# Decoder layer: grouped-query attention, cross-attention and a 4-bit gated feed-forward

A Trainium2 kernel in Tile, and a series of changes to it. Each change is traced through the code, then its result is given.

The kernel normalises eight [128, 512] blocks, then runs causal attention over 64 steps, one per key-value group and block, in 16 units of four steps; `att_s`, `att_t`, `att_v` and `att_o` form one step, and `proj_piece` projects the next unit's queries, keys and values meanwhile. fp32 operands are split into high and low F32R halves, so that in `mm3` three matmuls stand for one, and ScalarE, VectorE and GpSimd share the splits and the softmax. The 4-bit weights are unpacked to int8 between attention steps; cross-attention and the gated feed-forward follow, the latter as chains of matmuls rescaled in PSUM between groups. SBUF pools sit on two sides, and each tag has a fixed number of slots. The scheduler orders the work from the tiles' reads and writes and the edges that `issue_after` adds, and a tile takes its slot at its first write.

## The inputs

The reference program's inputs, by name, type and shape:

~~~text
x: float32 [8, 128, 512]
ctx_4096: float32 [8, 128, 512]
L0_attn_w_q: float32 [512, 4096]
L0_attn_w_k: float32 [512, 1024]
L0_attn_w_v: float32 [512, 1024]
L0_attn_w_o: float32 [4096, 512]
L0_ffn_gate_qweight: int32 [64, 1376]
L0_ffn_gate_scales: float16 [4, 1376]
L0_ffn_gate_zeros: int32 [4, 172]
L0_ffn_up_qweight: int32 [64, 1376]
L0_ffn_up_scales: float16 [4, 1376]
L0_ffn_up_zeros: int32 [4, 172]
L0_ffn_down_qweight: int32 [172, 512]
L0_ffn_down_scales: float16 [11, 512]
L0_ffn_down_zeros: int32 [11, 64]
~~~

## The kernel

This version passes the check below.

~~~python
from contextlib import ExitStack
import concourse.bass as bass
import concourse.tile as tile
from concourse import mybir
from concourse.masks import make_identity
from concourse._compat import with_exitstack
F32 = mybir.dt.float32
F32R = mybir.dt.float32r
F16 = mybir.dt.float16
BF16 = mybir.dt.bfloat16
I32 = mybir.dt.int32
I8 = mybir.dt.int8
AF = mybir.ActivationFunctionType
ALU = mybir.AluOpType
PSUM = bass.MemoryType.PSUM
P = 128
B = 8
H = 512
KT = 4
NG = 8
GH = 4
NH = 32
HB = 4
TH = 512
INTER = 1376
NFT = 11
EPS = 1e-5
SCALE = 128 ** -0.5
BIG = 3.0e38
NEG = -1.0e37
TINY = 1.0e-20
PSCALE = 2.0**15
NF_POOL = {"g": (0, 1, 2, 3, 4, 9, 10), "u": (0, 1, 2, 3, 4)}
@with_exitstack
def tile_decoder(
    ctx: ExitStack,
    tc: tile.TileContext,
    x: bass.AP,
    cx: bass.AP,
    wq: bass.AP,
    wk: bass.AP,
    wv: bass.AP,
    wo: bass.AP,
    gq: bass.AP,
    gs: bass.AP,
    gz: bass.AP,
    uq: bass.AP,
    us: bass.AP,
    uz: bass.AP,
    dq: bass.AP,
    dsc: bass.AP,
    dz: bass.AP,
    out: bass.AP,
):
    nc = tc.nc
    def pool(name, bufs=1, **kw):
        return tc.alloc_tile_pool(name=name, bufs=bufs, **kw)
    const = pool("const")
    xres = pool("xres")
    small = pool("small", 4)
    nqp = pool("nq")
    ident = const.tile([P, P], F32, name="ident")
    make_identity(nc, ident)
    mask = const.tile([P, P], F32, name="mask")
    nc.gpsimd.memset(mask, 0.0)
    nc.gpsimd.affine_select(
        mask, mask, [[-1, P]], ALU.is_ge, NEG, base=0, channel_multiplier=1
    )
    mhalf = const.tile([P, 1], F32, name="mhalf")
    nc.vector.memset(mhalf, -0.5)
    sh = const.tile([P, 1], I32, name="sh")
    nc.gpsimd.iota(sh, [[0, 1]], base=0, channel_multiplier=1)
    nc.vector.tensor_scalar(sh, sh, 7, 2, ALU.bitwise_and, ALU.logical_shift_left)
    xr = [xres.tile([P, H], F32, name=f"xr{b}", tag=f"xr{b}") for b in range(B)]
    def split(hi, lo, src, lo_eng=None):
        a = nc.scalar.copy(hi, src)
        b = (lo_eng or nc.vector).tensor_tensor(lo, src, hi.bitcast(F32), ALU.subtract)
        return a, b
    def issue_after(later, earlier):
        tc.add_manual_dep(
            later.ins,
            earlier.ins.name,
            mybir.DependencyInfo(mybir.DependencyClass.NoSync, mybir.DependencyReason.DATA),
            reason="pace",
        )
    def mm3(ps, parts, start=True, stop=True):
        n = len(parts)
        for i, (lh, ll, rh, rl) in enumerate(parts):
            nc.tensor.matmul(ps, lh, rh, start=start and i == 0, stop=False)
            nc.tensor.matmul(ps, lh, rl, start=False, stop=False)
            nc.tensor.matmul(ps, ll, rh, start=False, stop=stop and i == n - 1)
    def layernorm(dst, src):
        st = small.tile([P, 6], F32, name="st", tag="st")
        mv = small.tile([P, 2], F32, name="mv", tag="mv")
        first = nc.vector.bn_stats(st, src)
        nc.vector.bn_aggr(mv, st)
        rs = small.tile([P, 1], F32, name="rs", tag="rs")
        nc.vector.tensor_scalar(rs, mv[:, 1:2], EPS, None, ALU.add)
        rstd = small.tile([P, 1], F32, name="rstd", tag="rstd")
        power = nc.gpsimd.tensor_tensor(rstd, rs, mhalf, ALU.pow)
        last = nc.vector.tensor_scalar(
            dst, src, mv[:, 0:1], rstd, ALU.subtract, ALU.mult
        )
        return first, power, last
    psum = pool("psum", space=PSUM)
    BANKS = {"j": 2, "s": 2, "t": 1, "a": 1, "o": 2}
    def bank(tag, shape, name):
        return psum.tile(shape, F32, name=name, tag=tag, bufs=BANKS[tag])
    wop = pool("wo", 8)
    work = pool("work", 2)
    vp = pool("v", 8)
    kp = pool("k", 2)
    qp = pool("q", 7)
    rawp = pool("raw", 3)
    hp = pool("hT", side="right")
    wqp = pool("wq", 5, side="right")
    wkp = pool("wk", 1, side="right")
    wvp = pool("wv", 1, side="right")
    deqp = pool("deq", 1, side="right")
    hT = [
        [hp.tile([P, KT, TH], F32R, name=f"hT{p}{h}", tag=f"hT{p}{h}") for h in range(2)]
        for p in "hl"
    ]
    def prep(wpool, shape, src, name, fetched=None):
        raw = fetched or fetch(shape, src)
        hi = wpool.tile(shape, F32R, name=name + "h", tag=name + "h")
        lo = wpool.tile(shape, F32R, name=name + "l", tag=name + "l")
        return (hi, lo), split(hi, lo, raw, nc.gpsimd)
    def fetch(shape, src):
        raw = rawp.tile(shape, F32, name="raw", tag="raw")
        nc.sync.dma_start(raw, src)
        return raw
    wq_t, wk_t, wv_t, wo_t = {}, {}, {}, {}
    q_t, k_t, v_t = {}, {}, {}
    def cols(w, h):
        return w[:, h * P : (h + 1) * P].rearrange("(kt p) d -> p kt d", p=P)
    def prep_wq(h, fetched=None):
        wq_t[h], ins = prep(wqp, [P, KT, P], cols(wq, h), "wq", fetched)
        return ins
    def prep_wk(g, fetched=None):
        wk_t[g], ins = prep(wkp, [P, KT, P], cols(wk, g), "wk", fetched)
        return ins
    def prep_wv(pr, i):
        wv_t[pr, i], _ = prep(
            wvp,
            [P, 2, 2 * P],
            wv[i * 2 * P : (i + 1) * 2 * P, pr * 2 * P : (pr + 1) * 2 * P].rearrange(
                "(kt p) d -> p kt d", p=P
            ),
            f"wv{i}",
        )
    def prep_wo(h):
        wo_t[h], _ = prep(wop, [P, H], wo[h * P : (h + 1) * P, :], "wo")
    def transpose4(src, tag):
        ps = bank(tag, [P, KT, P], "ps_x")
        for k in range(KT):
            nc.tensor.transpose(ps[:, k, :], src[:, k * P : (k + 1) * P], ident)
        return ps
    def load_h(b, tag="s"):
        half, bb = divmod(b, HB)
        h1 = work.tile([P, H], F32, name="h1", tag=tag, bufs=2 if tag in ("s", "pt") else 1)
        ln = layernorm(h1, xr[b])
        ps = transpose4(h1, "o")
        cs = slice(bb * P, (bb + 1) * P)
        return ln + split(hT[0][half][:, :, cs], hT[1][half][:, :, cs], ps)
    def proj(ps, w, half, cs):
        wh, wl = w
        mm3(
            ps,
            [
                (wh[:, k, :], wl[:, k, :], hT[0][half][:, k, cs], hT[1][half][:, k, cs])
                for k in range(KT)
            ],
        )
    def proj_q(g, half, j, pieces=(slice(0, TH),)):
        ps = bank("j", [P, TH], "ps_q")
        qh = qp.tile([P, TH], F32R, name="qh", tag="qh")
        ql = qp.tile([P, TH], F32R, name="ql", tag="ql")
        q_t[g, half, j] = qh, ql
        for cs in pieces:
            proj(ps[:, cs], wq_t[g * GH + j], half, cs)
            split(qh[:, cs], ql[:, cs], ps[:, cs])
            yield
    def proj_k(g, half, pieces=((0, HB),)):
        ps = bank("j", [P, HB, P], "ps_k")
        k2 = kp.tile([P, HB, 2, P], F32R, name="k2", tag="k2")
        k_t[g, half] = k2
        for b0, b1 in pieces:
            cs = slice(b0 * P, b1 * P)
            proj(ps[:, b0:b1, :].rearrange("p b t -> p (b t)"), wk_t[g], half, cs)
            split(k2[:, b0:b1, 0, :], k2[:, b0:b1, 1, :], ps[:, b0:b1, :])
            yield
    def proj_v(pr, b):
        half, bb = divmod(b, HB)
        cs = slice(bb * P, (bb + 1) * P)
        ps = bank("j", [P, 2 * P], "ps_v")
        parts = []
        for k in range(KT):
            wh, wl = wv_t[pr, k // 2]
            parts.append(
                (
                    hT[0][half][:, k, cs],
                    hT[1][half][:, k, cs],
                    wh[:, k % 2, :],
                    wl[:, k % 2, :],
                )
            )
        mm3(ps, parts)
        vh = vp.tile([P, 2 * P], F32R, name="vh", tag="vh")
        vl = vp.tile([P, 2 * P], F32R, name="vl", tag="vl")
        split(vh, vl, ps)
        v_t[pr, b] = vh, vl
    def softmax_rows(s, psums, nheads, masked, mul_eng, scale=None):
        negm = small.tile([P, nheads], F32, name="negm", tag="negm")
        sums = small.tile([P, nheads], F32, name="sums", tag="sums")
        rec = small.tile([P, nheads], F32, name="rec", tag="rec")
        j = 0
        for ps in psums:
            n = ps.shape[1]
            if masked:
                nc.vector.tensor_tensor(
                    s[:, j : j + n, :],
                    ps[:, :, P : 2 * P],
                    mask.unsqueeze(1).to_broadcast([P, n, P]),
                    ALU.add,
                )
            else:
                nc.scalar.copy(s[:, j : j + n, :], ps[:, :, P : 2 * P])
            for i in range(n):
                nc.vector.tensor_tensor_reduce(
                    s[:, j + i, :],
                    ps[:, i, 0:P],
                    s[:, j + i, :],
                    -SCALE,
                    BIG,
                    ALU.add,
                    ALU.min,
                    negm[:, j + i : j + i + 1],
                )
            j += n
        for i in range(nheads):
            nc.scalar.activation(
                s[:, i, :],
                s[:, i, :],
                AF.Exp,
                bias=negm[:, i : i + 1],
                scale=-1.0,
                accum_out=sums[:, i : i + 1],
            )
        nc.vector.reciprocal(rec, sums)
        if scale is not None:
            mul_eng.tensor_scalar(rec, rec, scale, None, ALU.mult)
        mul_eng.tensor_tensor(
            s, s, rec.unsqueeze(2).to_broadcast([P, nheads, P]), ALU.mult
        )
    def run(gen):
        for _ in gen:
            pass
    st_p = {}
    st_t = {}
    st_a = {}
    def att_s(g, b):
        half, bb = divmod(b, HB)
        k2 = k_t[g, half]
        cs = slice(bb * P, (bb + 1) * P)
        pss = []
        for jp in range(2):
            ps = bank("s", [P, 2, 2 * P], "ps_sc")
            for i in range(2):
                qh, ql = q_t[g, half, 2 * jp + i]
                rhs = k2[:, bb, :, :].rearrange("p a t -> p (a t)")
                nc.tensor.matmul(ps[:, i, :], qh[:, cs], rhs, start=True, stop=False)
                nc.tensor.matmul(ps[:, i, :], ql[:, cs], rhs, start=False, stop=True)
            pss.append(ps)
        s = work.tile([P, GH, P], F32, name="s", tag="s")
        softmax_rows(s, pss, GH, True, nc.gpsimd, PSCALE)
        rows = s.rearrange("p a t -> p (a t)")
        pb = work.tile([P, 2, GH * P], F16, name="pb", tag="pb", bufs=1)
        nc.scalar.copy(pb[:, 0, :], rows)
        nc.gpsimd.tensor_tensor(pb[:, 1, :], rows, pb[:, 0, :], ALU.subtract)
        pt = work.tile([P, 2 * GH, P], F16, name="pt", tag="pt")
        nc.sync.dma_start_transpose(pt, pb.rearrange("p a t -> p (a t)"))
        st_p[g, b] = pt
    def att_t(g, b):
        pt = st_p.pop((g, b))
        th = work.tile([P, GH * P], F32R, name="th", tag="th", bufs=1)
        tl = work.tile([P, GH * P], F32R, name="tl", tag="tl", bufs=1)
        for k, t in enumerate((th, tl)):
            half = pt[:, k * GH : (k + 1) * GH, :].rearrange("p a t -> p (a t)")
            nc.vector.tensor_scalar(t, half, 1.0 / PSCALE, None, ALU.mult)
        st_t[g, b] = th, tl
    def att_v(g, b):
        th, tl = st_t.pop((g, b))
        vh, vl = v_t[g // 2, b]
        cs = slice((g % 2) * P, (g % 2 + 1) * P)
        ps = bank("a", [P, GH * P], "ps_at")
        mm3(ps, [(vh[:, cs], vl[:, cs], th, tl)])
        ah = work.tile([P, GH * P], F32R, name="ah", tag="ah", bufs=1)
        al = work.tile([P, GH * P], F32R, name="al", tag="al", bufs=1)
        split(ah, al, ps)
        st_a[g, b] = ah, al
    def att_o(g, b):
        ah, al = st_a.pop((g, b))
        ps = bank("o", [P, H], "ps_o")
        parts = []
        for j in range(GH):
            wh, wl = wo_t[g * GH + j]
            js = slice(j * P, (j + 1) * P)
            parts.append((ah[:, js], al[:, js], wh, wl))
        mm3(ps, parts)
        return nc.vector.tensor_tensor(xr[b], ps, xr[b], ALU.add)
    n8 = {
        "g": nqp.tile([P, KT, INTER], I8, name="n8g"),
        "u": nqp.tile([P, KT, INTER], I8, name="n8u"),
        "d": nqp.tile([P, NFT, H], I8, name="n8d"),
    }
    quant = {
        "g": (gq, gz, gs, KT, INTER),
        "u": (uq, uz, us, KT, INTER),
        "d": (dq, dz, dsc, NFT, H),
    }
    sT = {}
    rT = {}
    def col_scales(m, after):
        _, _, src, ngr, n = quant[m]
        nt = (n + P - 1) // P
        sT[m] = nqp.tile([P, nt, ngr], F32, name="sT" + m)
        nc.gpsimd.memset(sT[m], 1.0)
        ps = bank("j", [P, nt, ngr], "ps_st")
        for c0 in range(0, n, H):
            cw = min(n - c0, H)
            s16 = deqp.tile([P, 2 * H], F16, name="s16", tag="qr", bufs=2)
            nc.sync.dma_start(s16[:ngr, :cw], src[:, c0 : c0 + cw])
            s32 = deqp.tile([P, H], F32, name="s32", tag="qr", bufs=2)
            issue_after(nc.vector.tensor_copy(s32[:ngr, :cw], s16[:ngr, :cw]), after)
            for k in range(0, cw, P):
                w = min(P, cw - k)
                nc.tensor.transpose(
                    ps[:w, (c0 + k) // P, :], s32[:ngr, k : k + w], ident[:ngr, :ngr]
                )
        full = n // P
        nc.scalar.copy(sT[m][:, :full, :], ps[:, :full, :])
        if full < nt:
            w = n - full * P
            nc.scalar.copy(sT[m][:w, full, :], ps[:w, full, :])
        rT[m] = nqp.tile([P, nt, ngr], F32, name="rT" + m)
        nc.vector.tensor_scalar(rT[m], sT[m], 0.0, TINY, ALU.is_equal, ALU.mult)
        nc.vector.tensor_tensor(sT[m], sT[m], rT[m], ALU.add)
        nc.vector.reciprocal(rT[m], sT[m])
        nc.vector.tensor_tensor(
            rT[m][:, :, : ngr - 1], sT[m][:, :, : ngr - 1], rT[m][:, :, 1:], ALU.mult
        )
    def dequant(m, g, c0, c1, after):
        qsrc, zsrc, _, _, _ = quant[m]
        n = c1 - c0
        rows = min(16, qsrc.shape[0] - g * 16)
        p = rows * 8
        qr = deqp.tile([P, H], I32, name="qr", tag="qr", bufs=2)
        nc.sync.dma_start(
            qr[:p, :n],
            qsrc[g * 16 : g * 16 + rows, c0:c1]
            .rearrange("r n -> r () n")
            .to_broadcast([rows, 8, n]),
        )
        zw = deqp.tile([P, H // 8], I32, name="zw", tag="zw", bufs=2)
        nc.sync.dma_start(
            zw[:p, : n // 8],
            zsrc[g : g + 1, c0 // 8 : c1 // 8].to_broadcast([p, n // 8]),
        )
        zi = deqp.tile([P, H // 8, 8], I32, name="zi", tag="zi", bufs=1)
        for e in range(8):
            ins = nc.vector.tensor_scalar(
                zi[:p, : n // 8, e],
                zw[:p, : n // 8],
                4 * e,
                15,
                ALU.logical_shift_right,
                ALU.bitwise_and,
            )
            issue_after(ins, after)
        qi = deqp.tile([P, H], I32, name="qi", tag="qi", bufs=1)
        nc.vector.tensor_scalar(
            qi[:p, :n], qr[:p, :n], sh[:p], 15, ALU.logical_shift_right, ALU.bitwise_and
        )
        nc.vector.scalar_tensor_tensor(
            n8[m][:p, g, c0:c1],
            qi[:p, :n],
            -1.0,
            zi[:p, : n // 8, :].rearrange("p a e -> p (a e)"),
            ALU.add,
            ALU.subtract,
        )
    chunks = []
    for m in "gud":
        _, _, _, ngr, n = quant[m]
        for g in range(ngr):
            for c0 in range(0, n, H):
                chunks.append((m, g, c0, min(n, c0 + H)))
    def load_x(b):
        nc.sync.dma_start(xr[b], x[b])
    load_x(0)
    load_x(1)
    raw_k = fetch([P, KT, P], cols(wk, 0))
    load_x(2)
    load_x(3)
    raw_q = fetch([P, KT, P], cols(wq, 0))
    kgen = proj_k(0, 0, ((0, 2), (2, 4)))
    qgen = proj_q(0, 0, 0, (slice(0, 2 * P), slice(2 * P, 4 * P)))
    ln0 = load_h(0, "s")
    ln1 = load_h(1, "th")
    prep_wk(0, raw_k)
    next(kgen)
    ln2 = load_h(2, "ah")
    ln3 = load_h(3, "tl")
    issue_after(ln2[0], ln1[2])
    issue_after(ln2[2], ln1[4])
    issue_after(ln3[2], ln1[4])
    hi, lo = prep_wq(0, raw_q)
    issue_after(hi, ln1[3])
    issue_after(lo, ln3[1])
    next(qgen)
    next(kgen)
    next(qgen)
    warm = work.tile([P, TH], BF16, name="warm", tag="pb", bufs=1)
    nc.vector.memset(warm, 0.0)
    ps = bank("a", [P, TH], "ps_w")
    for _ in range(12):
        nc.tensor.matmul(ps, warm[:, :P], warm, start=True, stop=True)
    for j in range(1, GH):
        prep_wq(j)
    prep_wv(0, 0)
    prep_wv(0, 1)
    for j in range(1, GH):
        run(proj_q(0, 0, j))
    for b in range(HB, B):
        load_x(b)
    for b in range(HB):
        proj_v(0, b)
    for b in range(HB, B):
        ln = load_h(b)
        issue_after(ln[0], ln3[4])
    for j in range(GH):
        prep_wo(j)
    fl = {}
    xt = {"x": "j", "s": "j", "o": "j"}
    def x0(b):
        c = xa.tile([P, H], F32, name="c", tag="c")
        nc.sync.dma_start(c, cx[b])
        ch = xa.tile([P, H], F32R, name="ch", tag="ch")
        cl = xa.tile([P, H], F32R, name="cl", tag="cl")
        split(ch, cl, c, nc.gpsimd)
        psc = transpose4(c, xt["x"])
        c2 = xa.tile([P, KT, 2, P], F32R, name="c2", tag="c2", bufs=1)
        split(c2[:, :, 0, :], c2[:, :, 1, :], psc)
        fl["c", b] = ch, cl, c2
    def xA(b):
        h2 = xa.tile([P, H], F32, name="h2", tag="h", bufs=1)
        layernorm(h2, xr[b])
        psq = transpose4(h2, xt["x"])
        qh = xa.tile([P, KT, P], F32R, name="xqh", tag="xqh")
        ql = xa.tile([P, KT, P], F32R, name="xql", tag="xql", bufs=1)
        split(qh, ql, psq)
        fl["q", b] = qh, ql
    def xB(b):
        ch, cl, c2 = fl["c", b]
        qh, ql = fl.pop(("q", b))
        pss = bank(xt["s"], [P, 1, 2 * P], "ps_xs")
        for k in range(KT):
            rhs = c2[:, k, :, :].rearrange("p a t -> p (a t)")
            nc.tensor.matmul(pss[:, 0, :], qh[:, k, :], rhs, start=k == 0, stop=False)
            nc.tensor.matmul(pss[:, 0, :], ql[:, k, :], rhs, start=False, stop=k == KT - 1)
        s = xa.tile([P, 1, P], F32, name="xs", tag="xs")
        softmax_rows(s, [pss], 1, False, nc.vector)
        ph = xa.tile([P, P], F32R, name="xph", tag="xph")
        pl_ = xa.tile([P, P], F32R, name="xpl", tag="xpl")
        split(ph, pl_, s[:, 0, :])
        fl["p", b] = ph, pl_
    def xC(b):
        ch, cl, c2 = fl.pop(("c", b))
        ph, pl_ = fl.pop(("p", b))
        pso = bank(xt["o"], [P, H], "ps_xo")
        mm3(pso, [(ph, pl_, ch, cl)])
        nc.vector.tensor_tensor(xr[b], pso, xr[b], ALU.add)
    units = [(g, h) for g in range(NG - 2) for h in range(2)]
    units += [(NG - 2, 0), (NG - 1, 0), (NG - 2, 1), (NG - 1, 1)]
    steps = [(g, h * HB + bb) for g, h in units for bb in range(HB)]
    XATT = len(steps) - 2 * HB
    def projects_v(u):
        return u < len(units) and units[u][0] % 2 == 0
    free = [
        i for i in range(8, XATT) if not (projects_v(i // HB + 1) and i % HB in (1, 2))
    ]
    chunk_steps = free[: len(chunks)]
    assert len(chunk_steps) == len(chunks)
    x_steps = {
        1: lambda: (x0(0), xA(0)),
        2: lambda: (xB(0), x0(1), xA(1)),
        3: lambda: (xC(0), xB(1), x0(2), xA(2)),
        4: lambda: (xC(1), xB(2), x0(3), xA(3)),
        5: lambda: (xC(2), xB(3), h3_load(0), h3_load(1)),
        6: lambda: (xC(3), h3_load(2), x0(4)),
        7: lambda: (h3_load(3), xA(4)),
    }
    nf = {}
    def nf_load(m, t):
        w = min(P, INTER - t * P)
        if t < 5:
            nf[m, t] = wqp.tile(
                [P, KT, P], F32R, name="nf", tag={"g": "wqh", "u": "wql"}[m]
            )
        else:
            nf[m, t] = wop.tile(
                [P, KT, P], F32R, name="nf", tag={"g": "woh", "u": "wol"}[m]
            )
        eng = nc.gpsimd.tensor_copy if t in NF_POOL[m] else nc.scalar.copy
        eng(nf[m, t][:, :, :w], n8[m][:, :, t * P : t * P + w])
    h3 = {}
    def h3_load(b, tag="j"):
        half, bb = divmod(b, HB)
        if bb == 0:
            h3[half] = [
                hp.tile([P, KT, TH], F32R, name=f"h3{p}", tag=f"hT{p}{half}") for p in "hl"
            ]
        t = xa.tile([P, H], F32, name="h3", tag="h", bufs=1)
        layernorm(t, xr[b])
        ps = transpose4(t, tag)
        cs = slice(bb * P, (bb + 1) * P)
        split(h3[half][0][:, :, cs], h3[half][1][:, :, cs], ps)
    def proj_piece(u, j):
        if u >= len(units):
            return
        g, half = units[u]
        if j == 0:
            run(proj_k(g, half))
        run(proj_q(g, half, j))
        if projects_v(u) and j in (1, 2):
            for q in range(2):
                proj_v(g // 2, half * HB + (j - 1) * 2 + q)
    att_s(0, 0)
    proj_piece(1, 0)
    prev = None
    for i, (g, b) in enumerate(steps):
        u, bb = divmod(i, HB)
        half = b // HB
        if i == XATT + 1:
            for pl in (deqp, wvp, wkp):
                pl.release()
            xa = pool("xa", 2, side="right", reuse_waits="tile")
        if i + 1 < len(steps):
            att_s(*steps[i + 1])
        proj_piece(*divmod(i + 1 + HB, HB))
        if prev is not None:
            paced = att_o(*prev)
        att_t(g, b)
        att_v(g, b)
        if u + 2 < len(units) and units[u + 2][0] != units[u + 1][0]:
            prep_wq(units[u + 2][0] * GH + bb)
            if bb == 1:
                prep_wk(units[u + 2][0])
        if u + 1 < len(units) and units[u + 1][0] != g:
            prep_wo(units[u + 1][0] * GH + bb)
        if g % 2 == 0 and half == 1 and bb >= 2 and g // 2 + 1 < NG // 2:
            prep_wv(g // 2 + 1, bb - 2)
        if 3 <= i < 6:
            col_scales("gud"[i - 3], paced)
        if i in chunk_steps:
            dequant(*chunks[chunk_steps.index(i)], paced)
        if i - XATT in x_steps:
            x_steps[i - XATT]()
        for t in range(9):
            if i == XATT + (t + 1 if t < 5 else t - 1):
                nf_load("g", t)
                nf_load("u", t)
        prev = (g, b)
    att_o(*prev)
    for pl in (rawp, qp, kp, vp, work):
        pl.release()
    fw = pool("fw", reuse_waits="tile")
    fp = pool("fp", 2, reuse_waits="tile")
    ring = ["j", "s", "o"]
    count = [0, 0]
    class Chain:
        def __init__(self, rounds, w, ratios, parts, finish, act=None):
            self.rounds, self.w, self.ratios = rounds, w, ratios
            self.parts, self.finish, self.act = parts, finish, act
        def emit(self, r):
            if r == 0:
                count[0] += 1
                self.ps = bank(ring[count[0] % 3], [P, TH], "ps_c")
            ps = self.ps[: self.w]
            lh, rh, rl = self.parts(r)
            nc.tensor.matmul(ps, lh, rh, start=r == 0, stop=False, skip_group_check=r > 0)
            nc.tensor.matmul(ps, lh, rl, start=False, stop=True, skip_group_check=r > 0)
            if r == self.rounds - 1:
                self.finish(ps)
                return
            sc = self.ratios[: self.w, r : r + 1]
            count[1] += 1
            act = count[1] % 2 if self.act is None or r < 8 else self.act
            if act:
                nc.scalar.activation(ps, ps, AF.Copy, scale=sc)
            else:
                nc.vector.tensor_scalar(ps, ps, sc, None, ALU.mult)
    sg_t = {}
    it_t = {}
    def gate_up(half, t, m):
        w = min(P, INTER - t * P)
        def parts(g):
            hh, hl = h3[half]
            return nf[m, t][:, g, :w], hh[:, g, :], hl[:, g, :]
        def finish(ps):
            sc = sT[m][:w, t, KT - 1 : KT]
            if m == "g":
                sg = fp.tile([P, TH], F32, name="sg", tag="sg")
                nc.scalar.activation(sg[:w], ps, AF.Silu, scale=sc)
                sg_t[half, t] = sg
                return
            sg = sg_t.pop((half, t))
            pr = fp.tile([P, TH], F32, name="pr", tag="pr")
            nc.vector.scalar_tensor_tensor(pr[:w], ps, sc, sg[:w], ALU.mult, ALU.mult)
            ih = fw.tile([P, TH], F32R, name="ih", tag="ih", bufs=NFT)
            il = fw.tile([P, TH], F32R, name="il", tag="il", bufs=NFT)
            split(ih[:w], il[:w], pr[:w], nc.gpsimd if t % 2 or half == 0 else nc.vector)
            it_t[half, t] = ih, il
        return Chain(KT, w, rT[m][:, t, :], parts, finish)
    nd_t = {}
    def down_w(g):
        w = min(P, INTER - g * P)
        nd_t[g] = fw.tile([P, H], F32R, name="nfd", tag="nfd", bufs=NFT)
        for c in range(0, H, H // 2):
            cs = slice(c, c + H // 2)
            nc.gpsimd.tensor_copy(nd_t[g][:w, cs], n8["d"][:w, g, cs])
    def down(half, ct):
        cs = slice(ct * P, (ct + 1) * P)
        def parts(g):
            w = min(P, INTER - g * P)
            ih, il = it_t[half, g]
            return nd_t[g][:w, cs], ih[:w], il[:w]
        def finish(ps):
            o = late[0].tile([P, TH], F32, name="oT", tag="oT", bufs=4)
            sc = sT["d"][:, ct, NFT - 1 : NFT]
            if ct % 2:
                nc.scalar.activation(o, ps, AF.Copy, scale=sc)
            else:
                nc.vector.tensor_scalar(o, ps, sc, None, ALU.mult)
            pt = bank("ta"[ct % 2], [P, HB, P], "ps_f")
            for bb in range(HB):
                nc.tensor.transpose(pt[:, bb, :], o[:, bb * P : (bb + 1) * P], ident)
            o16 = late[0].tile([P, HB, P], F16, name="o16", tag="o16", bufs=2)
            nc.scalar.copy(o16, pt)
            ob = late[0].tile([P, HB, P], F32, name="ob", tag="ob", bufs=2)
            for bb in range(HB):
                b = half * HB + bb
                nc.vector.tensor_tensor(
                    ob[:, bb, :], xr[b][:, cs], o16[:, bb, :], ALU.add
                )
            nc.sync.dma_start(
                out[half * HB : (half + 1) * HB, :, cs].rearrange("b p c -> p b c"), ob
            )
        return Chain(NFT, P, rT["d"][:, ct, :], parts, finish, ct % 2 if half else None)
    xt.update(x="t", s="a", o="a")
    late = []
    def free_xa():
        xa.release()
        late.append(pool("late", side="right", reuse_waits="tile"))
    NC = 2 * NFT
    events = []
    D0, G1 = NC, NC + NFT
    D1 = G1 + NC
    for half, (gs_, ds_) in enumerate([(0, D0), (G1, D1)]):
        for c in range(NC):
            ch = gate_up(half, c // 2, "gu"[c % 2])
            for r in range(KT):
                events.append((gs_ + c + r, 1, c, lambda ch=ch, r=r: ch.emit(r)))
        for ct in range(KT):
            ch = down(half, ct)
            for r in range(NFT):
                st = ct * (0.5 if half else 1)
                events.append((ds_ + st + r, 1, NC + ct, lambda ch=ch, r=r: ch.emit(r)))
    xs = [
        lambda: (xB(4), x0(5), xA(5)),
        lambda: (xC(4), xB(5)),
        lambda: (x0(6), xA(6), h3_load(4, "t")),
        lambda: (xC(5), xB(6)),
        lambda: (x0(7), xA(7), h3_load(5, "t")),
        lambda: (xC(6), xB(7)),
        lambda: (xC(7), h3_load(6, "t")),
        lambda: h3_load(7, "t"),
        free_xa,
    ]
    for k, f in enumerate(xs):
        events.append((3 * k, 0, 1, f))
    for g in range(NFT):
        events.append((8 + g, 2, 0, lambda g=g: down_w(g)))
    for t in range(9, NFT):
        for k, m in enumerate("gu"):
            events.append((6 + 2 * (t - 9) + k, 2, 0, lambda m=m, t=t: nf_load(m, t)))
    for e in sorted(events, key=lambda e: e[:3]):
        e[3]()
    for pl in (late[0], wqp, hp, fp, fw, wop, psum, nqp, small, xres, const):
        pl.release()
_INS = [
    "x",
    "ctx_4096",
    "L0_attn_w_q",
    "L0_attn_w_k",
    "L0_attn_w_v",
    "L0_attn_w_o",
    "L0_ffn_gate_qweight",
    "L0_ffn_gate_scales",
    "L0_ffn_gate_zeros",
    "L0_ffn_up_qweight",
    "L0_ffn_up_scales",
    "L0_ffn_up_zeros",
    "L0_ffn_down_qweight",
    "L0_ffn_down_scales",
    "L0_ffn_down_zeros",
]
_OUTS = [((8, 128, 512), "float32")]
def kernel(**inputs):
    import numpy as _np
    import concourse.bacc as _bacc
    import concourse.tile as _tile
    from concourse import mybir as _mybir
    from concourse.bass_utils import run_bass_kernel_spmd as _run
    nc = _bacc.Bacc(
        "TRN2", target_bir_lowering=False, num_devices=1, dynamic_dma_scratch_size=1024
    )
    arrays, args = {}, []
    for name in _INS:
        a = _np.ascontiguousarray(inputs[name])
        arrays[f"in_{name}_dram"] = a
        args.append(
            nc.dram_tensor(
                f"in_{name}_dram", a.shape, _mybir.dt.from_np(a.dtype), kind="ExternalInput"
            ).ap()
        )
    for i, (shape, dtype) in enumerate(_OUTS):
        dt = _mybir.dt.from_np(_np.dtype(dtype))
        args.append(nc.dram_tensor(f"out_{i}_dram", shape, dt, kind="ExternalOutput").ap())
    with _tile.TileContext(nc, schedule_with_timeline_sim=True) as tc:
        tile_decoder(tc, *args)
    r = _run(nc, [arrays], core_ids=[0])
    got = tuple(r.results[0][f"out_{i}_dram"] for i in range(len(_OUTS)))
    return got[0]
~~~

## The check

Each version is built for the chip and then run in the instruction-level simulator with its race detector on. The run must end, and the outputs must be finite and agree with the reference within bounds. A version can fail by a data race (a PSUM bank conflict among them), a semaphore race, a deadlock, NaN or inf, wrong values, a read of memory that it has not written, or a refusal by the build. The simulator fills memory that was never written with NaN and refuses most reads of bytes that still belong to an earlier tile. Tile gives a tile its slot at its first write; tiles of one tag take their slots in the order in which the code first writes them, while other ready work may be reordered; a deadlock over slots is found when the kernel is built.

## Change 1, to the kernel above

~~~diff
--- before.py
+++ after.py
@@ -110,7 +110,7 @@
     work = pool("work", 2)
     vp = pool("v", 8)
     kp = pool("k", 2)
-    qp = pool("q", 7)
+    qp = pool("q", 6)
     rawp = pool("raw", 3)
     hp = pool("hT", side="right")
     wqp = pool("wq", 5, side="right")
~~~

The change cuts the slots of `qp`, which hold the `qh` and `ql` tiles, from seven to six. Two things are to be checked: whether the `att_s` matmuls that last read the oldest `qh` and `ql` can issue while a later `proj_q` split waits for their slots, and whether the two `j` banks held during that wait block nothing those matmuls need.

Unit 0 fills four `qh`/`ql` pairs, `proj_piece(1, 0)` the fifth and step 0 the sixth. At step 1 `proj_piece(1, 2)` asks for a seventh, which takes the slots of `q_t[0, 0, 0]`. Their last reader is `att_s(0, 3)`, written at step 2. What waits is the first write, `a = nc.scalar.copy(hi, src)`, and ready work may pass it. `att_s(0, 3)` reads `k_t[0, 0]` and unit 0's four pairs, all written before the loop, so its matmuls can issue. In general piece 2 of unit u+1, at step 4u+1, waits for readers of step 4u+2.

During the wait `proj_piece(1, 2)` holds one `j` bank, and `proj_piece(1, 3)`, waiting for the same readers, comes to hold the other. `att_s(0, 3)` writes `s` banks, which `softmax_rows` of `att_s(0, 2)` empties. Behind that stand `s`, `pb`, `pt`, `th` and `ah`, with banks `a` and `o`, and `v_t` tiles that come earlier in the `j` order. The circle never closes, and both splits proceed.

Verdict: it passes the check.

Result: the version passed the check.

## Change 2, to the kernel above

~~~diff
--- before.py
+++ after.py
@@ -210,7 +210,7 @@
         vl = vp.tile([P, 2 * P], F32R, name="vl", tag="vl")
         split(vh, vl, ps)
         v_t[pr, b] = vh, vl
-    def softmax_rows(s, psums, nheads, masked, mul_eng, scale=None):
+    def softmax_rows(s, psums, nheads, masked, mul_eng):
         negm = small.tile([P, nheads], F32, name="negm", tag="negm")
         sums = small.tile([P, nheads], F32, name="sums", tag="sums")
         rec = small.tile([P, nheads], F32, name="rec", tag="rec")
@@ -248,8 +248,6 @@
                 accum_out=sums[:, i : i + 1],
             )
         nc.vector.reciprocal(rec, sums)
-        if scale is not None:
-            mul_eng.tensor_scalar(rec, rec, scale, None, ALU.mult)
         mul_eng.tensor_tensor(
             s, s, rec.unsqueeze(2).to_broadcast([P, nheads, P]), ALU.mult
         )
@@ -273,11 +271,13 @@
                 nc.tensor.matmul(ps[:, i, :], ql[:, cs], rhs, start=False, stop=True)
             pss.append(ps)
         s = work.tile([P, GH, P], F32, name="s", tag="s")
-        softmax_rows(s, pss, GH, True, nc.gpsimd, PSCALE)
+        softmax_rows(s, pss, GH, True, nc.gpsimd)
         rows = s.rearrange("p a t -> p (a t)")
         pb = work.tile([P, 2, GH * P], F16, name="pb", tag="pb", bufs=1)
-        nc.scalar.copy(pb[:, 0, :], rows)
-        nc.gpsimd.tensor_tensor(pb[:, 1, :], rows, pb[:, 0, :], ALU.subtract)
+        nc.scalar.activation(pb[:, 0, :], rows, AF.Copy, scale=PSCALE)
+        nc.gpsimd.scalar_tensor_tensor(
+            pb[:, 1, :], rows, PSCALE, pb[:, 0, :], ALU.mult, ALU.subtract
+        )
         pt = work.tile([P, 2 * GH, P], F16, name="pt", tag="pt")
         nc.sync.dma_start_transpose(pt, pb.rearrange("p a t -> p (a t)"))
         st_p[g, b] = pt
~~~

The change takes the `PSCALE` factor out of `softmax_rows` and applies it where `att_s` writes the two halves of `pb`. Two things are to be checked: whether both halves of `pb` carry exactly the scale that `att_t` divides out, and whether `nc.gpsimd` accepts `scalar_tensor_tensor` with these operands.

`rows` now holds plain probabilities, at most 1. The high half is `nc.scalar.activation(pb[:, 0, :], rows, AF.Copy, scale=PSCALE)`, the fp16 rounding of `rows` times 32768, below fp16's largest value of 65504. The low half is specified as `rows` times `PSCALE` minus `pb[:, 0, :]`, the remainder at the same scale. `att_t` multiplies both by `1.0 / PSCALE`, an exact power of two, so the scale is consistent.

The low half is written by `nc.gpsimd.scalar_tensor_tensor`, one instruction with an immediate and two tensor inputs. The kernel's other uses of this instruction, into `n8[m]` in `dequant` and into `pr` in `finish`, are called on `nc.vector`. The instruction belongs to the Vector engine; GpSimd has the separate `tensor_scalar` and `tensor_tensor` forms, which the removed lines used.

The call names its engine, so the scheduler has no choice to make. The first such instruction is created by `att_s(0, 0)`, ahead of the step loop, and the build refuses it there before anything runs.

Verdict: the build refuses it.

Result: the version was refused by the build.

~~~text
ValueError: I-566: Engine Pool is invalid for TensorScalarPtr instruction. Must be DVE. A scalar_tensor_tensor runs only on the Vector engine (DVE), and the compiler refuses the program. Use nc.vector.scalar_tensor_tensor
  line 742, in kernel: tile_decoder(tc, *args)
  line 539, in tile_decoder: att_s(0, 0)
  line 278, in att_s: nc.gpsimd.scalar_tensor_tensor(
~~~

## Change 3, on top of change 1

~~~diff
--- before.py
+++ after.py
@@ -29,7 +29,6 @@
 BIG = 3.0e38
 NEG = -1.0e37
 TINY = 1.0e-20
-PSCALE = 2.0**15
 NF_POOL = {"g": (0, 1, 2, 3, 4, 9, 10), "u": (0, 1, 2, 3, 4)}
 @with_exitstack
 def tile_decoder(
@@ -158,7 +157,7 @@
         return ps
     def load_h(b, tag="s"):
         half, bb = divmod(b, HB)
-        h1 = work.tile([P, H], F32, name="h1", tag=tag, bufs=2 if tag in ("s", "pt") else 1)
+        h1 = work.tile([P, H], F32, name="h1", tag=tag)
         ln = layernorm(h1, xr[b])
         ps = transpose4(h1, "o")
         cs = slice(bb * P, (bb + 1) * P)
@@ -210,7 +209,7 @@
         vl = vp.tile([P, 2 * P], F32R, name="vl", tag="vl")
         split(vh, vl, ps)
         v_t[pr, b] = vh, vl
-    def softmax_rows(s, psums, nheads, masked, mul_eng, scale=None):
+    def softmax_rows(s, psums, nheads, masked, mul_eng):
         negm = small.tile([P, nheads], F32, name="negm", tag="negm")
         sums = small.tile([P, nheads], F32, name="sums", tag="sums")
         rec = small.tile([P, nheads], F32, name="rec", tag="rec")
@@ -248,8 +247,6 @@
                 accum_out=sums[:, i : i + 1],
             )
         nc.vector.reciprocal(rec, sums)
-        if scale is not None:
-            mul_eng.tensor_scalar(rec, rec, scale, None, ALU.mult)
         mul_eng.tensor_tensor(
             s, s, rec.unsqueeze(2).to_broadcast([P, nheads, P]), ALU.mult
         )
@@ -273,21 +270,16 @@
                 nc.tensor.matmul(ps[:, i, :], ql[:, cs], rhs, start=False, stop=True)
             pss.append(ps)
         s = work.tile([P, GH, P], F32, name="s", tag="s")
-        softmax_rows(s, pss, GH, True, nc.gpsimd, PSCALE)
-        rows = s.rearrange("p a t -> p (a t)")
-        pb = work.tile([P, 2, GH * P], F16, name="pb", tag="pb", bufs=1)
-        nc.scalar.copy(pb[:, 0, :], rows)
-        nc.gpsimd.tensor_tensor(pb[:, 1, :], rows, pb[:, 0, :], ALU.subtract)
-        pt = work.tile([P, 2 * GH, P], F16, name="pt", tag="pt")
-        nc.sync.dma_start_transpose(pt, pb.rearrange("p a t -> p (a t)"))
-        st_p[g, b] = pt
+        softmax_rows(s, pss, GH, True, nc.gpsimd)
+        st_p[g, b] = s
     def att_t(g, b):
-        pt = st_p.pop((g, b))
-        th = work.tile([P, GH * P], F32R, name="th", tag="th", bufs=1)
-        tl = work.tile([P, GH * P], F32R, name="tl", tag="tl", bufs=1)
-        for k, t in enumerate((th, tl)):
-            half = pt[:, k * GH : (k + 1) * GH, :].rearrange("p a t -> p (a t)")
-            nc.vector.tensor_scalar(t, half, 1.0 / PSCALE, None, ALU.mult)
+        pr = st_p.pop((g, b))
+        ps = bank("t", [P, GH, P], "ps_pt")
+        for j in range(GH):
+            nc.tensor.transpose(ps[:, j, :], pr[:, j, :], ident)
+        th = work.tile([P, GH * P], F32R, name="th", tag="th")
+        tl = work.tile([P, GH * P], F32R, name="tl", tag="tl")
+        split(th, tl, ps.rearrange("p a t -> p (a t)"))
         st_t[g, b] = th, tl
     def att_v(g, b):
         th, tl = st_t.pop((g, b))
@@ -295,8 +287,8 @@
         cs = slice((g % 2) * P, (g % 2 + 1) * P)
         ps = bank("a", [P, GH * P], "ps_at")
         mm3(ps, [(vh[:, cs], vl[:, cs], th, tl)])
-        ah = work.tile([P, GH * P], F32R, name="ah", tag="ah", bufs=1)
-        al = work.tile([P, GH * P], F32R, name="al", tag="al", bufs=1)
+        ah = work.tile([P, GH * P], F32R, name="ah", tag="ah")
+        al = work.tile([P, GH * P], F32R, name="al", tag="al")
         split(ah, al, ps)
         st_a[g, b] = ah, al
     def att_o(g, b):
@@ -421,7 +413,7 @@
     next(qgen)
     next(kgen)
     next(qgen)
-    warm = work.tile([P, TH], BF16, name="warm", tag="pb", bufs=1)
+    warm = const.tile([P, TH], BF16, name="warm")
     nc.vector.memset(warm, 0.0)
     ps = bank("a", [P, TH], "ps_w")
     for _ in range(12):
~~~

The change replaces the fp16 split and DMA transpose of the probabilities with TensorE transposes into bank `t`, and gives `th`, `tl`, `ah` and `al` the pool's default two slots. Two things are to be checked: whether `load_h` and the attention functions request the same slot count for each shared tag, and whether each `s` slot is read by `att_t` before a later `att_s` needs it.

`load_h` now asks for `h1` without `bufs`, so tags `s`, `th`, `ah` and `tl` take the two slots of `work = pool("work", 2)`. `att_s` asks for `s`, `att_t` for `th` and `tl`, and `att_v` for `ah` and `al`, all without `bufs`: two against two on every shared tag. Four second slots add 8,192 B, `pb` and `pt` give back 6,144 and `warm` in `const` costs 1,024. At the widest point, with `xa` open, the pools need 226,624 B of 229,376.

The `s` tile of step i+1 is written during step i and takes the slot of step i-1. That slot's last readers are the four `nc.tensor.transpose` calls of `att_t` in step i-1, already written by then. They fill one `t` bank of 4 × 128 fp32, 2,048 B, which `split(th, tl, ...)` empties. Its `th` and `tl` slots were freed by `att_v` two steps back. Each `s` slot therefore comes free before it is needed, and the fp32 values carry no factor to divide out.

Verdict: it passes the check.

Result: the version passed the check.

## Change 4, on top of change 3

~~~diff
--- before.py
+++ after.py
@@ -109,7 +109,7 @@
     work = pool("work", 2)
     vp = pool("v", 8)
     kp = pool("k", 2)
-    qp = pool("q", 6)
+    qp = pool("q", 7)
     rawp = pool("raw", 3)
     hp = pool("hT", side="right")
     wqp = pool("wq", 5, side="right")
@@ -287,8 +287,8 @@
         cs = slice((g % 2) * P, (g % 2 + 1) * P)
         ps = bank("a", [P, GH * P], "ps_at")
         mm3(ps, [(vh[:, cs], vl[:, cs], th, tl)])
-        ah = work.tile([P, GH * P], F32R, name="ah", tag="ah")
-        al = work.tile([P, GH * P], F32R, name="al", tag="al")
+        ah = work.tile([P, GH * P], F32R, name="ah", tag="ah", bufs=1)
+        al = work.tile([P, GH * P], F32R, name="al", tag="al", bufs=1)
         split(ah, al, ps)
         st_a[g, b] = ah, al
     def att_o(g, b):
@@ -413,7 +413,7 @@
     next(qgen)
     next(kgen)
     next(qgen)
-    warm = const.tile([P, TH], BF16, name="warm")
+    warm = work.tile([P, TH], BF16, name="warm", tag="pb", bufs=1)
     nc.vector.memset(warm, 0.0)
     ps = bank("a", [P, TH], "ps_w")
     for _ in range(12):
~~~

The change raises `qp` to seven slots, gives `ah` and `al` in `att_v` one slot each, and moves `warm` from `const` to tag `pb` of `work`. Two things are to be checked: whether the pools fit in SBUF with the seventh `qh` and `ql`, and whether `load_h` and `att_v` request the same slot count for tag `ah`.

The seventh `qh` and `ql` add 4,096 B. `warm` moves 1,024 B from `const` to `work`, and one slot fewer for each of `ah` and `al` returns 4,096. With `ah` at the one slot that `att_v` asks, the total equals that of the version it starts from: 145,728 B on the left and, with `xa` open, 80,896 on the right, or 226,624 of 229,376. That fits, but it rests on the count for `ah`.

Tag `ah` of `work` has two users. The prologue calls `ln2 = load_h(2, "ah")`, whose `h1 = work.tile([P, H], F32, name="h1", tag=tag)` takes the pool's default of two. At step 0 `att_v` asks for the same tag with `bufs=1`. One tag shares one set of slots, so two and one cannot both hold.

`att_t` comes just before in that step and agrees, since `th` and `tl` are two on both sides. `al` is asked for in `att_v` alone. The request for `ah` in the first `att_v` is thus the one that the build refuses.

Verdict: the build refuses it.

Result: the version was refused by the build.

~~~text
AssertionError: In a pool, same tags must have the same bufs, align_bytes and offset, but bufs 1 != 2 or align_bytes 32 != 32 or offset None != None for ah
  line 734, in kernel: tile_decoder(tc, *args)
  line 547, in tile_decoder: att_v(g, b)
  line 290, in att_v: ah = work.tile([P, GH * P], F32R, name="ah", tag="ah", bufs=1)
~~~

## Change 5, to the kernel above

~~~diff
--- before.py
+++ after.py
@@ -158,7 +158,7 @@
         return ps
     def load_h(b, tag="s"):
         half, bb = divmod(b, HB)
-        h1 = work.tile([P, H], F32, name="h1", tag=tag, bufs=2 if tag in ("s", "pt") else 1)
+        h1 = work.tile([P, H], F32, name="h1", tag=tag)
         ln = layernorm(h1, xr[b])
         ps = transpose4(h1, "o")
         cs = slice(bb * P, (bb + 1) * P)
~~~

The change drops the explicit `bufs` from the `h1` tile in `load_h`, so every tag passed there takes the default of `work`. Two things are to be checked: whether `load_h` agrees with `att_t` and `att_v` on the slot count of `th`, `tl` and `ah`, and whether the pools fit in SBUF with the slots those tags reserve.

The prologue calls `load_h` with `"s"`, `"th"`, `"ah"` and `"tl"` in turn. Without `bufs`, each request takes the default of `work = pool("work", 2)`. `att_s` asks for `s` with that default too, two against two. `att_t` asks for `th` and `tl` with `bufs=1`, and `att_v` asks for `ah` with `bufs=1`, so three tags carry two counts. Slots of a tag are shared, and the counts must match. Step 0 calls `att_t` before `att_v`, and `th` is its first tile, so the build stops at that request.

The three extra slots of 2,048 B would be a second fault. Left pools grow from 146,752 to 152,896 B. Once `xa` opens, the right holds `hp` 32,768, `wqp` 20,480 and `xa` 27,648, together 80,896. The sum is 233,792 B, above the 224 KiB (229,376 B) per partition given by the Trainium skill's page "SBUF — State Buffer". `xa` opens at step `XATT + 1`, which is 57, whereas the clash on `th` is met at step 0.

Verdict: the build refuses it.

Result: the version was refused by the build.

~~~text
AssertionError: In a pool, same tags must have the same bufs, align_bytes and offset, but bufs 1 != 2 or align_bytes 32 != 32 or offset None != None for th
  line 742, in kernel: tile_decoder(tc, *args)
  line 554, in tile_decoder: att_t(g, b)
  line 286, in att_t: th = work.tile([P, GH * P], F32R, name="th", tag="th", bufs=1)
~~~

## Change 6, on top of change 3

~~~diff
--- before.py
+++ after.py
@@ -157,7 +157,7 @@
         return ps
     def load_h(b, tag="s"):
         half, bb = divmod(b, HB)
-        h1 = work.tile([P, H], F32, name="h1", tag=tag)
+        h1 = work.tile([P, H], F32, name="h1", tag=tag, bufs=2 if tag in ("s", "pt") else 1)
         ln = layernorm(h1, xr[b])
         ps = transpose4(h1, "o")
         cs = slice(bb * P, (bb + 1) * P)
@@ -287,8 +287,8 @@
         cs = slice((g % 2) * P, (g % 2 + 1) * P)
         ps = bank("a", [P, GH * P], "ps_at")
         mm3(ps, [(vh[:, cs], vl[:, cs], th, tl)])
-        ah = work.tile([P, GH * P], F32R, name="ah", tag="ah")
-        al = work.tile([P, GH * P], F32R, name="al", tag="al")
+        ah = work.tile([P, GH * P], F32R, name="ah", tag="ah", bufs=1)
+        al = work.tile([P, GH * P], F32R, name="al", tag="al", bufs=1)
         split(ah, al, ps)
         st_a[g, b] = ah, al
     def att_o(g, b):
@@ -518,18 +518,7 @@
         ps = transpose4(t, tag)
         cs = slice(bb * P, (bb + 1) * P)
         split(h3[half][0][:, :, cs], h3[half][1][:, :, cs], ps)
-    def proj_piece(u, j):
-        if u >= len(units):
-            return
-        g, half = units[u]
-        if j == 0:
-            run(proj_k(g, half))
-        run(proj_q(g, half, j))
-        if projects_v(u) and j in (1, 2):
-            for q in range(2):
-                proj_v(g // 2, half * HB + (j - 1) * 2 + q)
     att_s(0, 0)
-    proj_piece(1, 0)
     prev = None
     for i, (g, b) in enumerate(steps):
         u, bb = divmod(i, HB)
@@ -538,13 +527,26 @@
             for pl in (deqp, wvp, wkp):
                 pl.release()
             xa = pool("xa", 2, side="right", reuse_waits="tile")
-        if i + 1 < len(steps):
+        att_t(g, b)
+        def proj_piece():
+            if u + 1 == len(units):
+                return
+            ng, nhalf = units[u + 1]
+            if bb == 0:
+                run(proj_k(ng, nhalf))
+            run(proj_q(ng, nhalf, bb))
+            if projects_v(u + 1) and bb in (1, 2):
+                for q in range(2):
+                    proj_v(ng // 2, nhalf * HB + (bb - 1) * 2 + q)
+        last = bb == HB - 1
+        if i + 1 < len(steps) and not last:
             att_s(*steps[i + 1])
-        proj_piece(*divmod(i + 1 + HB, HB))
         if prev is not None:
             paced = att_o(*prev)
-        att_t(g, b)
         att_v(g, b)
+        proj_piece()
+        if i + 1 < len(steps) and last:
+            att_s(*steps[i + 1])
         if u + 2 < len(units) and units[u + 2][0] != units[u + 1][0]:
             prep_wq(units[u + 2][0] * GH + bb)
             if bb == 1:
~~~

The change sets `bufs` explicitly for `h1`, `ah` and `al`, and reorders each step so that `att_t` leads and `proj_piece` follows `att_v`. Two things are to be checked: whether each new `qh` and `ql` finds one of six slots whose `att_s` readers can already issue, and whether `load_h` and `att_t` request the same slot count for `th` and `tl`.

The query piece for unit u+1 is now written at step 4u+`bb`, with j = `bb`. With six slots, pieces 0 and 1 replace pieces 2 and 3 of unit u-1, whose last reader, the `att_s` of step 4u-1's block, was written at step 4u-2. Pieces 2 and 3 replace pieces 0 and 1 of unit u, last read by the `att_s` for step 4u+3's block. At step 4u+2 `last` is false, so that `att_s` stands before `proj_piece()` in the step. Every slot's readers are already written, and this place holds.

`load_h` again passes `bufs=2 if tag in ("s", "pt") else 1`, so `ln1 = load_h(1, "th")` and `ln3 = load_h(3, "tl")` reserve one slot each. `att_t` still writes `th = work.tile([P, GH * P], F32R, name="th", tag="th")` with the pool's default of two. `ah` agrees at one on both sides; `th` and `tl` do not.

`att_t(g, b)` now heads step 0 and asks for `th` first. One tag cannot have one slot and two, so the build refuses that request.

Verdict: the build refuses it.

Result: the version was refused by the build.

~~~text
AssertionError: In a pool, same tags must have the same bufs, align_bytes and offset, but bufs 2 != 1 or align_bytes 32 != 32 or offset None != None for th
  line 736, in kernel: tile_decoder(tc, *args)
  line 530, in tile_decoder: att_t(g, b)
  line 280, in att_t: th = work.tile([P, GH * P], F32R, name="th", tag="th")
~~~

## Change 7, to the kernel above

~~~diff
--- before.py
+++ after.py
@@ -526,18 +526,7 @@
         ps = transpose4(t, tag)
         cs = slice(bb * P, (bb + 1) * P)
         split(h3[half][0][:, :, cs], h3[half][1][:, :, cs], ps)
-    def proj_piece(u, j):
-        if u >= len(units):
-            return
-        g, half = units[u]
-        if j == 0:
-            run(proj_k(g, half))
-        run(proj_q(g, half, j))
-        if projects_v(u) and j in (1, 2):
-            for q in range(2):
-                proj_v(g // 2, half * HB + (j - 1) * 2 + q)
     att_s(0, 0)
-    proj_piece(1, 0)
     prev = None
     for i, (g, b) in enumerate(steps):
         u, bb = divmod(i, HB)
@@ -546,13 +535,26 @@
             for pl in (deqp, wvp, wkp):
                 pl.release()
             xa = pool("xa", 2, side="right", reuse_waits="tile")
-        if i + 1 < len(steps):
+        att_t(g, b)
+        def proj_piece():
+            if u + 1 == len(units):
+                return
+            ng, nhalf = units[u + 1]
+            if bb == 0:
+                run(proj_k(ng, nhalf))
+            run(proj_q(ng, nhalf, bb))
+            if projects_v(u + 1) and bb in (1, 2):
+                for q in range(2):
+                    proj_v(ng // 2, nhalf * HB + (bb - 1) * 2 + q)
+        last = bb == HB - 1
+        if i + 1 < len(steps) and not last:
             att_s(*steps[i + 1])
-        proj_piece(*divmod(i + 1 + HB, HB))
         if prev is not None:
             paced = att_o(*prev)
-        att_t(g, b)
         att_v(g, b)
+        proj_piece()
+        if i + 1 < len(steps) and last:
+            att_s(*steps[i + 1])
         if u + 2 < len(units) and units[u + 2][0] != units[u + 1][0]:
             prep_wq(units[u + 2][0] * GH + bb)
             if bb == 1:
~~~

The change reorders each attention step so that `att_t` leads, `proj_piece` follows `att_v`, and a unit's last step issues the next `att_s` after the projection. Two things are to be checked: whether the last `proj_k` is emitted before `wkp` is released at `XATT + 1`, and whether the single `th` and `tl` slots are read by `att_v` before the next `att_t` writes them.

There are 16 units and 64 steps, so `XATT` is 56 and `wkp` is released at the head of step 57. `proj_piece` projects unit u+1 and runs `proj_k` at `bb == 0`. The last unit, 15, is projected from u = 14, so its `proj_k` is written at step 56, one step before the release. The single `wk` slots are refilled at `bb == 1`, step 4u+1, after the `proj_k` at step 4u that reads the old weights. The last `proj_v` belongs to unit 14 and is written at step 54, so `wvp` is also finished with.

`att_t` of step i writes `th` and `tl`; `att_v` of the same step reads them in three matmuls. The next `att_t` stands at the head of step i+1, after those readers. `att_v` itself needs `ah` and `al`, which `att_o(*prev)` has read just before it. At a unit's last step `att_s` follows `proj_piece()`, so all four query pairs and `k2` of the next unit are written before it reads them.

Verdict: it passes the check.

Result: the version passed the check.
